# A change to a kernel

A Trainium2 kernel in Tile for eight cores. Each change is traced through the code before it is run; then its result is given, and at the end why.

## The inputs

From the reference program:

~~~python
kernel_name = 'mk_conv_seq_d2_conv_nchw64_06bdce'
~~~

The reference program's inputs, by name, type and shape, before any split over the cores:

~~~text
x: bfloat16 [16, 64, 64, 64]
L0_conv_wq: bfloat16 [64, 64, 1, 1]
L0_conv_q_gamma: bfloat16 [64]
L0_conv_q_beta: bfloat16 [64]
L0_conv_q_mean: bfloat16 [64]
L0_conv_q_var: bfloat16 [64]
L0_conv_wk: bfloat16 [64, 64, 3, 3]
L0_conv_k_gamma: bfloat16 [64]
L0_conv_k_beta: bfloat16 [64]
L0_conv_k_mean: bfloat16 [64]
L0_conv_k_var: bfloat16 [64]
L0_conv_wv: bfloat16 [64, 64, 1, 1]
L0_conv_v_gamma: bfloat16 [64]
L0_conv_v_beta: bfloat16 [64]
L0_conv_v_mean: bfloat16 [64]
L0_conv_v_var: bfloat16 [64]
L0_conv_pos_h: bfloat16 [64, 3, 1]
L0_conv_pos_w: bfloat16 [64, 1, 3]
L0_conv_o_gamma: bfloat16 [64]
L0_conv_o_beta: bfloat16 [64]
L0_conv_o_mean: bfloat16 [64]
L0_conv_o_var: bfloat16 [64]
L1_conv_Wg: bfloat16 [32, 64]
L1_conv_bg: bfloat16 [32]
L1_conv_Wt: bfloat16 [32, 64]
L1_conv_bt: bfloat16 [32]
L1_conv_Wp: bfloat16 [32, 64]
L1_conv_bp: bfloat16 [32]
L1_conv_Ww: bfloat16 [64, 32]
L1_conv_bw: bfloat16 [64]
~~~

## The kernel

This version passes the check below.

~~~python
import ml_dtypes
import numpy as np
import concourse.bass as bass
import concourse.tile as tile
from concourse import mybir
BF = mybir.dt.bfloat16
F32 = mybir.dt.float32
ACT = mybir.ActivationFunctionType
ALU = mybir.AluOpType
AX = mybir.AxisListType
SHIFT = 24.0
EPS = 1e-5
def input_shard_spec():
    return {"x": (("core_a", "core_b", "hbm"), None, None, None)}
TL = [0, 1, 2, 3, 5, 6, 7, 8]
POOL_PV = (2, 8)
def _consts():
    ident = np.eye(128, dtype=np.float32)
    p = np.arange(128)
    ih = np.arange(16)
    m16 = ((p[:, None] // 64 == ih[None, :] // 8) & ((p[:, None] % 64) // 8 == ih[None, :] % 8)).astype(np.float32)
    z = np.zeros((128, 136), np.float32)
    z[p, 7 + 8 * (p % 16)] = 1.0
    sab = np.zeros((128, 2, 32), np.float32)
    sab[:, 0, :16] = m16
    sab[:, 1, 16:] = m16
    dsel = np.zeros((128, 2), np.float32)
    dsel[32, 0] = 1.0
    dsel[96, 1] = 1.0
    return np.concatenate([ident, m16, z, sab.reshape(128, 64), dsel], axis=1)
def kernel(tc, ins, outs):
    nc = tc.nc
    out = outs[0]
    g = {k.replace("L0_conv_", "").replace("L1_conv_", ""): v for k, v in ins.items()}
    cst_np = _consts()
    NCST = cst_np.shape[1]
    cst_d = nc.inline_tensor(cst_np.astype(ml_dtypes.bfloat16), name="consts")
    with (
        tc.sbuf_pool(name="cst", bufs=1) as cp,
        tc.sbuf_pool(name="big", bufs=1) as bp,
        tc.sbuf_pool(name="work", bufs=2) as wp,
        tc.sbuf_pool(name="pp", bufs=6) as ppool,
        tc.tile_pool(name="dr", bufs=1, space=bass.MemoryType.DRAM) as dp,
        nc.allow_low_precision(reason="bf16 attention weights"),
    ):
        x_sb = bp.tile([128, 4096], BF, name="x_sb")
        xsrc = g["x"].rearrange("b c h w -> (b c) (h w)")
        cst = cp.tile([128, NCST], BF, name="cst")
        wk_n = cp.tile([64, 64, 9], BF, name="wk_n")
        wqv_n = cp.tile([64, 2, 64], BF, name="wqv_n")
        par = cp.tile([32, 128], BF, name="par")
        wl = cp.tile([96, 64], BF, name="wl")
        wwn = cp.tile([64, 128], BF, name="wwn")
        nc.vector.memset(par[:], 0.0)
        nc.vector.memset(wwn[:], 0.0)
        names = [n + s for n in "qkvo" for s in ("_var", "_gamma", "_beta", "_mean")]
        def pload(eng, r, src, rep, n):
            eng.dma_start(
                out=par[r : r + 1, :].rearrange("p (r c) -> p r c", r=rep)[:, :, 0:n],
                in_=src.unsqueeze(0).unsqueeze(0).broadcast_to([1, rep, n]),
            )
        nc.scalar.dma_start(out=cst[:], in_=cst_d[:, :])
        nc.sync.dma_start(out=wk_n[:], in_=g["wk"].rearrange("o i a b -> o i (a b)"))
        for r, nm in enumerate(names):
            pload(nc.gpsimd if r % 4 < 2 else nc.sync, r, g[nm][:], 2, 64)
        for k, nm in enumerate(("wq", "wv")):
            nc.scalar.dma_start(out=wqv_n[:, k, :], in_=g[nm].rearrange("o i a b -> o (i a b)"))
        for k in range(4):
            nc.sync.dma_start(out=x_sb[:, 1024 * k : 1024 * k + 1024], in_=xsrc[:, 1024 * k : 1024 * k + 1024])
        pload(nc.gpsimd, 16, g["bt"][:], 4, 32)
        pload(nc.gpsimd, 17, g["bw"][:], 2, 64)
        pload(nc.gpsimd, 24, g["bg"][:], 2, 32)
        for k, nm in enumerate(("pos_h", "pos_w")):
            srcT = g[nm].rearrange("c a b -> (a b) c")
            for r in range(2):
                nc.sync.dma_start(out=par[18 + 3 * k : 21 + 3 * k, 64 * r : 64 * r + 64], in_=srcT)
        for k, nm in enumerate(("Wt", "Wp", "Wg")):
            nc.sync.dma_start(out=wl[32 * k : 32 * k + 32, :], in_=g[nm][:, :])
        nc.sync.dma_start(out=wwn[:, 0:32], in_=g["Ww"][:, :])
        ident = cst[:, 0:128]
        m16 = cst[:, 128:144]
        zsel = cst[:, 144:280]
        sab = cst[:, 280:344].rearrange("p (a k) -> p a k", a=2)
        dsel = cst[:, 344:346]
        kE = bp.tile([128, 66, 66], BF, name="kE")
        vE = bp.tile([128, 66, 66], BF, name="vE")
        kO = bp.tile([128, 66, 64], BF, name="kO")
        vO = bp.tile([128, 66, 64], BF, name="vO")
        for t in (kE, vE):
            nc.vector.memset(t[:, 0, :], 0.0)
            nc.vector.memset(t[:, 65, :], 0.0)
            nc.vector.memset(t[:, 1:65, 0:1], 0.0)
            nc.vector.memset(t[:, 1:65, 65:66], 0.0)
        for t in (kO, vO):
            nc.vector.memset(t[:, 0, :], 0.0)
            nc.vector.memset(t[:, 65, :], 0.0)
        q = [bp.tile([128, 512], BF, name=f"q{c}") for c in range(8)]
        xm = [bp.tile([128, 512], BF, name=f"xm{c}") for c in range(8)]
        th = [bp.tile([128, 512], BF, name=f"th{c}") for c in range(8)]
        fi = [bp.tile([128, 512], BF, name=f"fi{c}") for c in range(8)]
        gt = [bp.tile([128, 4, 2, 64], BF, name=f"gt{c}") for c in range(8)]
        rdall = bp.tile([128, 8, 64], BF, name="rdall")
        for c in range(8):
            nc.gpsimd.memset(gt[c][:, :, :, 32:64], 0.0)
            nc.gpsimd.memset(gt[c][:, :, :, 32:33], 1.0)
        with (
            tc.psum_pool(name="l0", bufs=2) as l0p,
            tc.psum_pool(name="acc", bufs=2) as accp,
            tc.psum_pool(name="fp", bufs=2) as fpool,
        ):
            prm_ps = l0p.tile([128, 32], BF, tag="l0", name="prm_ps")
            nc.tensor.transpose(prm_ps[:], par[:], ident[:32, :32])
            prm = cp.tile([128, 32], F32, name="prm")
            nc.vector.tensor_copy(prm[:], prm_ps[:])
            pv4 = prm[:, 0:16].rearrange("p (n s) -> p n s", s=4)
            sd = cp.tile([128, 4], F32, name="sd")
            inv = cp.tile([128, 4], F32, name="inv")
            bia = cp.tile([128, 4], F32, name="bia")
            nc.vector.tensor_scalar(sd[:], pv4[:, :, 0], EPS, None, ALU.add)
            nc.scalar.activation(sd[:], sd[:], ACT.Sqrt)
            nc.vector.reciprocal(inv[:], sd[:])
            nc.vector.tensor_tensor(inv[:], inv[:], pv4[:, :, 1], ALU.mult)
            nc.vector.tensor_tensor(bia[:], inv[:], pv4[:, :, 3], ALU.mult)
            nc.vector.tensor_tensor(bia[:], pv4[:, :, 2], bia[:], ALU.subtract)
            nc.vector.tensor_tensor(inv[:, 2:3], inv[:, 2:3], inv[:, 3:4], ALU.mult)
            nc.vector.tensor_tensor(bia[:, 2:3], bia[:, 2:3], inv[:, 3:4], ALU.mult)
            wsc = cp.tile([64, 11, 2, 64], BF, name="wsc")
            wT = cp.tile([128, 11, 128], BF, name="wT")
            nc.gpsimd.memset(wT[:], 0.0)
            for r in range(2):
                nc.vector.tensor_scalar(wsc[:, 0:9, r, :], wk_n[:].rearrange("p c t -> p t c"), inv[0:64, 1:2], None, ALU.mult)
            nc.vector.tensor_scalar(wsc[:, 9], wqv_n[:, 0, :].unsqueeze(1).broadcast_to([64, 2, 64]), inv[0:64, 0:1], None, ALU.mult)
            nc.vector.tensor_scalar(wsc[:, 10], wqv_n[:, 1, :].unsqueeze(1).broadcast_to([64, 2, 64]), inv[0:64, 2:3], None, ALU.mult)
            for a, n in ((0, 6), (6, 5)):
                tp = l0p.tile([128, 8, 64], BF, tag="l0", name="tp")
                for k in range(n):
                    nc.tensor.transpose(tp[:, k, :], wsc[:, a + k].rearrange("p r c -> p (r c)"), ident[:64, :64])
                for i in range(2):
                    sl = slice(64 * i, 64 * i + 64)
                    nc.vector.tensor_copy(wT[sl, a : a + n, sl], tp[sl, :n, :])
            pos = cp.tile([128, 3, 3], F32, name="pos")
            posw = cp.tile([128, 9, 16], BF, name="posw")
            nc.vector.tensor_tensor(pos[:], prm[:, 18:21].unsqueeze(2).broadcast_to([128, 3, 3]), prm[:, 21:24].unsqueeze(1).broadcast_to([128, 3, 3]), ALU.add)
            nc.vector.tensor_tensor(posw[:], pos[:].rearrange("p a b -> p (a b)").unsqueeze(2).broadcast_to([128, 9, 16]), m16.unsqueeze(1).broadcast_to([128, 9, 16]), ALU.mult)
            posu = cp.tile([128, 8, 16], BF, name="posu")
            nc.vector.tensor_copy(posu[:, 0:4, :], posw[:, 0:4, :])
            nc.vector.tensor_copy(posu[:, 4:8, :], posw[:, 5:9, :])
            wld = cp.tile([96, 2, 64], BF, name="wld")
            wpr = cp.tile([128, 4, 128], BF, name="wpr")
            nc.gpsimd.memset(wpr[:], 0.0)
            nc.vector.tensor_copy(wld[:], wl[:].unsqueeze(1).broadcast_to([96, 2, 64]))
            nc.vector.tensor_copy(wwn[:, 64:96], wwn[:, 0:32])
            tp = l0p.tile([128, 8, 64], BF, tag="l0", name="tp")
            tpf = tp[:].rearrange("p a b -> p (a b)")
            nc.tensor.transpose(tpf[:, 0:96], wld[:].rearrange("p r c -> p (r c)"), ident[:96, :96])
            nc.tensor.transpose(tpf[:, 128:192], wwn[:], ident[:64, :64])
            for i in range(2):
                sl = slice(64 * i, 64 * i + 64)
                for k in range(2):
                    nc.vector.tensor_copy(
                        wpr[sl, k, sl].rearrange("p (r d) -> p r d", r=2), tpf[sl, 32 * k : 32 * k + 32].unsqueeze(1).broadcast_to([64, 2, 32])
                    )
                nc.vector.tensor_copy(wpr[sl, 2, 32 * i : 32 * i + 32], tpf[sl, 64:96])
                nc.vector.tensor_copy(wpr[sl, 3, sl], tpf[sl, 128:192])
            wtT, wpT, wgT, wwT = (wpr[:, k, :] for k in range(4))
            bgc = cp.tile([128, 1], BF, name="bgc")
            bwv = cp.tile([128, 1], F32, name="bwv")
            nc.vector.tensor_copy(bgc[:], prm[:, 24:25])
            bps = l0p.tile([128, 1], F32, tag="l0", name="bps")
            nc.tensor.matmul(bps[:], wwT, bgc[:], start=True, stop=True)
            nc.vector.tensor_tensor(bwv[:], bps[:], prm[:, 17:18], ALU.add)
            nsh = cp.tile([128, 1], F32, name="nsh")
            nc.vector.memset(nsh[:], -SHIFT)
            x3 = x_sb[:].rearrange("p (h w) -> p h w", w=64)
            def conv(c):
                r0 = 8 * c
                xs = x_sb[:, 512 * c : 512 * c + 512]
                kp = l0p.tile([128, 8, 64], F32, tag="l0", name="kp")
                order = [(1, 1)] + [(a, b) for a in range(3) for b in range(3) if (a, b) != (1, 1)]
                for n, (a, b) in enumerate(order):
                    lo, hi = r0 + a - 1, r0 + a + 7
                    o0 = max(0, -lo)
                    o1 = 8 - max(0, hi - 64)
                    c0, c1 = (1, 64) if b == 0 else ((0, 63) if b == 2 else (0, 64))
                    nc.tensor.matmul(
                        kp[:, o0:o1, c0:c1], wT[:, a * 3 + b, :], x3[:, lo + o0 : lo + o1, c0 + b - 1 : c1 + b - 1],
                        start=(n == 0), stop=(n == 8),
                    )
                nc.vector.tensor_scalar(kE[:, r0 + 1 : r0 + 9, 1:65], kp[:], bia[:, 1:2], 0.0, ALU.add, ALU.max)
                nc.gpsimd.tensor_copy(kO[:, r0 + 1 : r0 + 9, :], kE[:, r0 + 1 : r0 + 9, 1:65])
                qp = l0p.tile([128, 512], F32, tag="l0", name="qp")
                nc.tensor.matmul(qp[:], wT[:, 9, :], xs, start=True, stop=True)
                nc.vector.tensor_scalar(q[c][:], qp[:], bia[:, 0:1], 0.0, ALU.add, ALU.max)
                vp = l0p.tile([128, 8, 64], F32, tag="l0", name="vp")
                nc.tensor.matmul(vp[:], wT[:, 10, :], xs, start=True, stop=True)
                nc.scalar.activation(vE[:, r0 + 1 : r0 + 9, 1:65], vp[:], ACT.Identity, bias=bia[:, 2:3])
                nc.gpsimd.tensor_copy(vO[:, r0 + 1 : r0 + 9, :], vE[:, r0 + 1 : r0 + 9, 1:65])
            def win3(E, O, r0, dx, dy0=0, ndy=3):
                src = O if dx == 1 else E
                c0 = 0 if dx != 2 else 2
                v = src[:, r0 + dy0 : r0 + dy0 + 8, c0 : c0 + 64]
                rs = v.ap[1][0]
                return bass.AP(v.tensor, v.offset, [list(v.ap[0]), [rs, ndy], [rs, 8], [1, 64]])
            st = {}
            def logit(c):
                r0 = 8 * c
                qk = wp.tile([128, 9, 512], BF, name="qk")
                qk5 = qk[:].rearrange("p (a b) (h w) -> p a b h w", b=3, w=64)
                q3 = q[c][:].rearrange("p (h w) -> p h w", w=64).unsqueeze(1).broadcast_to([128, 3, 8, 64])
                for dx in range(3):
                    nc.vector.tensor_tensor(qk5[:, :, dx], win3(kE, kO, r0, dx), q3, ALU.mult)
                lg = l0p.tile([128, 512], F32, tag="l0", name="lg")
                for r in range(4):
                    nc.tensor.matmul(lg[32 * r : 32 * r + 32, :], posu[:, 2 * r : 2 * r + 2, :].rearrange("p a b -> p (a b)"), q[c][:], start=True, stop=False, skip_group_check=True, tile_position=(0, 32 * r))
                for b in range(2):
                    for r in range(4):
                        nc.tensor.matmul(lg[32 * r : 32 * r + 32, :], sab[:, b, :], qk[:, TL[2 * r + b], :], start=False, stop=(b == 1), skip_group_check=True, tile_position=(0, 32 * r))
                l4 = l0p.tile([16, 512], F32, tag="l0", name="l4")
                nc.tensor.matmul(l4[:], posw[:, 4, :], q[c][:], start=True, stop=False)
                nc.tensor.matmul(l4[:], m16, qk[:, 4, :], start=False, stop=True)
                P8 = wp.tile([128, 512], BF, name="P8")
                P1 = wp.tile([16, 512], BF, name="P1")
                nc.scalar.activation(P8[:], lg[:], ACT.Exp, bias=nsh[:])
                nc.scalar.activation(P1[:], l4[:], ACT.Exp, bias=nsh[:16, :])
                pd = dp.tile([10, 16, 512], BF, name=f"pd{c}")
                nc.sync.dma_start(out=pd[0:4].rearrange("t g n -> (t g) n"), in_=P8[0:64, :])
                nc.sync.dma_start(out=pd[5:9].rearrange("t g n -> (t g) n"), in_=P8[64:128, :])
                nc.sync.dma_start(out=pd[4], in_=P1[:])
                ab = wp.tile([128, 10, 512], BF, name="ab")
                den = l0p.tile([128, 64], F32, tag="l0", name="den")
                for s in range(8):
                    nc.tensor.matmul(den[:], zsel[:, 7 - s : 135 - s], P8[:, 64 * s : 64 * s + 64], start=(s == 0), stop=False)
                for s in range(8):
                    nc.tensor.matmul(den[:], zsel[0:16, 7 - s : 135 - s], P1[:, 64 * s : 64 * s + 64], start=False, stop=(s == 7))
                nc.vector.reciprocal(rdall[:, c, :], den[:])
                nc.sync.dma_start(out=pd[9].rearrange("g (s n) -> (g s) n", s=8), in_=rdall[:, c, :])
                abf = ab[:].rearrange("(g c) t n -> c g t n", c=8)
                for k in range(8):
                    nc.sync.dma_start(out=abf[k], in_=pd[:].rearrange("t g n -> g t n"))
                st[c] = (ab, ab[:, 9, :])
            def pvs(c):
                r0 = 8 * c
                ab, rb = st[c]
                ab5 = ab[:, 0:9, :].rearrange("p (a b) (h w) -> p a b h w", b=3, w=64)
                for t in POOL_PV:
                    dy, dx = divmod(t, 3)
                    nc.gpsimd.tensor_tensor(ab5[:, dy : dy + 1, dx], win3(vE, vO, r0, dx, dy, 1), ab5[:, dy : dy + 1, dx], ALU.mult)
                for dx in range(3):
                    dys = [dy for dy in range(3) if dy * 3 + dx not in POOL_PV]
                    d0, nd = dys[0], len(dys)
                    nc.vector.tensor_tensor(ab5[:, d0 : d0 + nd, dx], win3(vE, vO, r0, dx, d0, nd), ab5[:, d0 : d0 + nd, dx], ALU.mult)
                sm = l0p.tile([128, 512], F32, tag="l0", name="sm")
                ts_ = [t for t in (0, 3, 6, 1, 4, 7, 2, 5, 8) if t not in POOL_PV] + list(POOL_PV)
                for n, t in enumerate(ts_):
                    nc.tensor.matmul(sm[:], ident, ab[:, t, :], start=(n == 0), stop=(n == 8))
                xr = wp.tile([128, 512], F32, name="xr")
                nc.vector.tensor_tensor(xr[:], sm[:], rb, ALU.mult)
                nc.vector.tensor_scalar(xm[c][:], xr[:], bia[:, 3:4], 0.0, ALU.add, ALU.max)
            def proj(c):
                tps = l0p.tile([128, 512], F32, tag="l0", name="tps")
                nc.tensor.matmul(tps[:], wtT, xm[c][:], start=True, stop=True)
                nc.vector.tensor_scalar(th[c][:], tps[:], prm[:, 16:17], None, ALU.add)
                fps = l0p.tile([128, 512], F32, tag="l0", name="fps")
                nc.tensor.matmul(fps[:], wpT, xm[c][:], start=True, stop=True)
                nc.vector.tensor_copy(fi[c][:], fps[:])
                gp = l0p.tile([128, 4, 2, 32], F32, tag="l0", name="gp")
                for m in range(4):
                    nc.tensor.matmul(gp[:, m].rearrange("p a b -> p (a b)"), xm[c][:, 128 * m : 128 * m + 128], wgT[:, 0:64], start=True, stop=True)
                nc.vector.tensor_copy(gt[c][:, :, :, 0:32], gp[:])
            acc = {}
            pend = []
            def av(s):
                j, c, pr, Ps, first, last = s
                for k in range(2):
                    for i in range(2):
                        m = 2 * pr + k
                        nc.tensor.matmul(
                            acc[j][64 * i : 64 * i + 64, :], gt[c][:, m, i, :], Ps[i][:, k, :],
                            start=(first and m == 0), stop=(last and m == 3), skip_group_check=True,
                        )
            def step(j, c, pr, first, last):
                if first and pr == 0:
                    acc[j] = accp.tile([128, 512], F32, tag="acc", name="acc")
                Ps = []
                for i in range(2):
                    ft = fpool.tile([128, 2, 512], F32, tag="f", name="ft")
                    for k in range(2):
                        m = 2 * pr + k
                        rg = slice(32 * (2 * i + k), 32 * (2 * i + k) + 32)
                        nc.tensor.matmul(ft[:, k, :], fi[c][rg, 128 * m : 128 * m + 128], th[j][rg, :], start=True, stop=True)
                    pt = ppool.tile([128, 2, 512], BF, tag="p", name="pt")
                    nc.scalar.activation(pt[:], ft[:], ACT.Exp)
                    Ps.append(pt)
                pend.append((j, c, pr, Ps, first, last))
                if len(pend) > 1:
                    av(pend.pop(0))
            def flush():
                while pend:
                    av(pend.pop(0))
            def epi(j):
                Y = wp.tile([128, 512], BF, name="Y")
                nc.vector.tensor_copy(Y[:], acc[j][:])
                dps = l0p.tile([128, 4, 2], F32, tag="l0", name="dps")
                wps = l0p.tile([128, 4, 128], F32, tag="l0", name="wps")
                for m in range(4):
                    nc.tensor.matmul(dps[:, m, :], Y[:, 128 * m : 128 * m + 128], dsel, start=True, stop=True)
                    nc.tensor.matmul(wps[:, m, :], Y[:, 128 * m : 128 * m + 128], wwT, start=True, stop=True)
                rec = wp.tile([128, 4, 2], F32, name="rec")
                nc.vector.reciprocal(rec[:], dps[:])
                yT = wp.tile([128, 4, 2, 64], BF, name="yT")
                nc.vector.tensor_tensor(yT[:], wps[:].rearrange("p m (i o) -> p m i o", i=2), rec[:].unsqueeze(3).broadcast_to([128, 4, 2, 64]), ALU.mult)
                fin = l0p.tile([128, 512], F32, tag="l0", name="fin")
                nc.tensor.matmul(fin[:], ident, xm[j][:], start=True, stop=False)
                for m in range(4):
                    nc.tensor.matmul(fin[:, 128 * m : 128 * m + 128], yT[:, m].rearrange("p i o -> p (i o)"), ident, start=False, stop=(m == 3))
                yo = wp.tile([128, 512], BF, name="yo")
                nc.vector.tensor_scalar(yo[:], fin[:], bwv[:, 0:1], None, ALU.add)
                every = wp.tile([128, 8, 512], BF, name="every")
                with tc.collective(replica_groups=[list(range(8))], shared_outs=[every[:]], sems=1) as cc:
                    (recv,) = cc.sems
                    cc.remote_dma_broadcast_einops(every[:], yo[:], remote_sem=recv, repeat="R p f -> S p R f")
                    cc.wait_inc(recv, 16, acquire=[every[:]])
                nc.sync.dma_start(
                    out=out.rearrange("(r i) c h w -> (i c) r (h w)", i=2)[:, :, 512 * j : 512 * j + 512], in_=every[:]
                )
            for n in range(-3, 10):
                if 0 <= n < 8:
                    pvs(n)
                    proj(n)
                if 0 <= n + 1 < 8:
                    logit(n + 1)
                if 0 <= n + 3 < 8:
                    conv(n + 3)
                c = n - 1
                if 0 <= c < 8:
                    js = [0, 1] if c != 1 else [1, 0, 1]
                    for pr in range(2):
                        step(0, c, pr, c == 0, c == 7)
                    if c == 1:
                        for pr in range(2):
                            step(1, 0, pr, True, False)
                    if c >= 1:
                        for pr in range(2):
                            step(1, c, pr, False, c == 7)
            flush()
            epi(0)
            for j in range(2, 8):
                for c in range(8):
                    for pr in range(2):
                        step(j, c, pr, c == 0, c == 7)
                    if c == 1:
                        epi(j - 1)
            flush()
            epi(7)
~~~

## The check

Each version is built for the chip and then run in the instruction-level simulator with its race detector on. The run must end, and the outputs must be finite and agree with the reference within bounds. A version can fail by a data race, a semaphore race, a deadlock, NaN or inf, wrong values, a read of memory that it has not written, or a refusal by the build. The simulator fills memory that was never written with NaN and refuses most reads of bytes that still belong to an earlier tile. Tile gives a tile its slot at its first write; tiles of one tag take their slots in the order in which the code first writes them, while other ready work may be reordered; a deadlock over slots is found when the kernel is built.

## Change 1, to the kernel above

~~~diff
--- before.py
+++ after.py
@@ -103,12 +103,14 @@
         for c in range(8):
             nc.gpsimd.memset(gt[c][:, :, :, 32:64], 0.0)
             nc.gpsimd.memset(gt[c][:, :, :, 32:33], 1.0)
-        with (
-            tc.psum_pool(name="l0", bufs=2) as l0p,
-            tc.psum_pool(name="acc", bufs=2) as accp,
-            tc.psum_pool(name="fp", bufs=2) as fpool,
-        ):
-            prm_ps = l0p.tile([128, 32], BF, tag="l0", name="prm_ps")
+        with tc.psum_pool(name="ps", bufs=1) as psp:
+            cnt = {"l0": 0, "f1": 0, "f2": 0, "acc": 0}
+            def bank(b, shape, dtype, name):
+                return psp.tile(shape, dtype, name=name, tag=f"{name}_{b}", offset=2048 * b)
+            def l0t(shape, dtype, name):
+                cnt["l0"] += 1
+                return bank(cnt["l0"] % 2, shape, dtype, name)
+            prm_ps = l0t([128, 32], BF, "prm_ps")
             nc.tensor.transpose(prm_ps[:], par[:], ident[:32, :32])
             prm = cp.tile([128, 32], F32, name="prm")
             nc.vector.tensor_copy(prm[:], prm_ps[:])
@@ -132,7 +134,7 @@
             nc.vector.tensor_scalar(wsc[:, 9], wqv_n[:, 0, :].unsqueeze(1).broadcast_to([64, 2, 64]), inv[0:64, 0:1], None, ALU.mult)
             nc.vector.tensor_scalar(wsc[:, 10], wqv_n[:, 1, :].unsqueeze(1).broadcast_to([64, 2, 64]), inv[0:64, 2:3], None, ALU.mult)
             for a, n in ((0, 6), (6, 5)):
-                tp = l0p.tile([128, 8, 64], BF, tag="l0", name="tp")
+                tp = l0t([128, 8, 64], BF, "tp")
                 for k in range(n):
                     nc.tensor.transpose(tp[:, k, :], wsc[:, a + k].rearrange("p r c -> p (r c)"), ident[:64, :64])
                 for i in range(2):
@@ -150,7 +152,7 @@
             nc.gpsimd.memset(wpr[:], 0.0)
             nc.vector.tensor_copy(wld[:], wl[:].unsqueeze(1).broadcast_to([96, 2, 64]))
             nc.vector.tensor_copy(wwn[:, 64:96], wwn[:, 0:32])
-            tp = l0p.tile([128, 8, 64], BF, tag="l0", name="tp")
+            tp = l0t([128, 8, 64], BF, "tp")
             tpf = tp[:].rearrange("p a b -> p (a b)")
             nc.tensor.transpose(tpf[:, 0:96], wld[:].rearrange("p r c -> p (r c)"), ident[:96, :96])
             nc.tensor.transpose(tpf[:, 128:192], wwn[:], ident[:64, :64])
@@ -166,18 +168,19 @@
             bgc = cp.tile([128, 1], BF, name="bgc")
             bwv = cp.tile([128, 1], F32, name="bwv")
             nc.vector.tensor_copy(bgc[:], prm[:, 24:25])
-            bps = l0p.tile([128, 1], F32, tag="l0", name="bps")
+            bps = l0t([128, 1], F32, "bps")
             nc.tensor.matmul(bps[:], wwT, bgc[:], start=True, stop=True)
             nc.vector.tensor_tensor(bwv[:], bps[:], prm[:, 17:18], ALU.add)
             nsh = cp.tile([128, 1], F32, name="nsh")
             nc.vector.memset(nsh[:], -SHIFT)
             x3 = x_sb[:].rearrange("p (h w) -> p h w", w=64)
-            def conv(c):
-                r0 = 8 * c
-                xs = x_sb[:, 512 * c : 512 * c + 512]
-                kp = l0p.tile([128, 8, 64], F32, tag="l0", name="kp")
+            def convk(c, part):
+                r0 = 8 * c
+                if part == 0:
+                    st["kp"] = l0t([128, 8, 64], F32, "kp")
+                kp = st["kp"]
                 order = [(1, 1)] + [(a, b) for a in range(3) for b in range(3) if (a, b) != (1, 1)]
-                for n, (a, b) in enumerate(order):
+                for n, (a, b) in list(enumerate(order))[5 * part : 5 + 4 * part]:
                     lo, hi = r0 + a - 1, r0 + a + 7
                     o0 = max(0, -lo)
                     o1 = 8 - max(0, hi - 64)
@@ -186,14 +189,28 @@
                         kp[:, o0:o1, c0:c1], wT[:, a * 3 + b, :], x3[:, lo + o0 : lo + o1, c0 + b - 1 : c1 + b - 1],
                         start=(n == 0), stop=(n == 8),
                     )
-                nc.vector.tensor_scalar(kE[:, r0 + 1 : r0 + 9, 1:65], kp[:], bia[:, 1:2], 0.0, ALU.add, ALU.max)
+            def evac_relu(o, i, b, act):
+                if act:
+                    nc.scalar.activation(o, i, ACT.Relu, bias=b)
+                else:
+                    nc.vector.tensor_scalar(o, i, b, 0.0, ALU.add, ALU.max)
+            def convk_ev(c, act):
+                r0 = 8 * c
+                evac_relu(kE[:, r0 + 1 : r0 + 9, 1:65], st["kp"][:], bia[:, 1:2], act)
                 nc.gpsimd.tensor_copy(kO[:, r0 + 1 : r0 + 9, :], kE[:, r0 + 1 : r0 + 9, 1:65])
-                qp = l0p.tile([128, 512], F32, tag="l0", name="qp")
-                nc.tensor.matmul(qp[:], wT[:, 9, :], xs, start=True, stop=True)
-                nc.vector.tensor_scalar(q[c][:], qp[:], bia[:, 0:1], 0.0, ALU.add, ALU.max)
-                vp = l0p.tile([128, 8, 64], F32, tag="l0", name="vp")
-                nc.tensor.matmul(vp[:], wT[:, 10, :], xs, start=True, stop=True)
-                nc.scalar.activation(vE[:, r0 + 1 : r0 + 9, 1:65], vp[:], ACT.Identity, bias=bia[:, 2:3])
+            def convq(c, act):
+                qp = l0t([128, 512], F32, "qp")
+                nc.tensor.matmul(qp[:], wT[:, 9, :], x_sb[:, 512 * c : 512 * c + 512], start=True, stop=True)
+                evac_relu(q[c][:], qp[:], bia[:, 0:1], act)
+            def convv(c, act):
+                r0 = 8 * c
+                vp = l0t([128, 8, 64], F32, "vp")
+                nc.tensor.matmul(vp[:], wT[:, 10, :], x_sb[:, 512 * c : 512 * c + 512], start=True, stop=True)
+                vd = vE[:, r0 + 1 : r0 + 9, 1:65]
+                if act:
+                    nc.scalar.activation(vd, vp[:], ACT.Identity, bias=bia[:, 2:3])
+                else:
+                    nc.vector.tensor_scalar(vd, vp[:], bia[:, 2:3], None, ALU.add)
                 nc.gpsimd.tensor_copy(vO[:, r0 + 1 : r0 + 9, :], vE[:, r0 + 1 : r0 + 9, 1:65])
             def win3(E, O, r0, dx, dy0=0, ndy=3):
                 src = O if dx == 1 else E
@@ -202,22 +219,27 @@
                 rs = v.ap[1][0]
                 return bass.AP(v.tensor, v.offset, [list(v.ap[0]), [rs, ndy], [rs, 8], [1, 64]])
             st = {}
-            def logit(c):
-                r0 = 8 * c
-                qk = wp.tile([128, 9, 512], BF, name="qk")
-                qk5 = qk[:].rearrange("p (a b) (h w) -> p a b h w", b=3, w=64)
+            def qkp(c, dx):
+                r0 = 8 * c
+                if dx == 0:
+                    st["qk", c] = wp.tile([128, 9, 512], BF, name="qk")
+                qk5 = st["qk", c][:].rearrange("p (a b) (h w) -> p a b h w", b=3, w=64)
                 q3 = q[c][:].rearrange("p (h w) -> p h w", w=64).unsqueeze(1).broadcast_to([128, 3, 8, 64])
-                for dx in range(3):
-                    nc.vector.tensor_tensor(qk5[:, :, dx], win3(kE, kO, r0, dx), q3, ALU.mult)
-                lg = l0p.tile([128, 512], F32, tag="l0", name="lg")
+                nc.vector.tensor_tensor(qk5[:, :, dx], win3(kE, kO, r0, dx), q3, ALU.mult)
+            def logits(c):
+                qk = st["qk", c]
+                lg = l0t([128, 512], F32, "lg")
                 for r in range(4):
                     nc.tensor.matmul(lg[32 * r : 32 * r + 32, :], posu[:, 2 * r : 2 * r + 2, :].rearrange("p a b -> p (a b)"), q[c][:], start=True, stop=False, skip_group_check=True, tile_position=(0, 32 * r))
                 for b in range(2):
                     for r in range(4):
                         nc.tensor.matmul(lg[32 * r : 32 * r + 32, :], sab[:, b, :], qk[:, TL[2 * r + b], :], start=False, stop=(b == 1), skip_group_check=True, tile_position=(0, 32 * r))
-                l4 = l0p.tile([16, 512], F32, tag="l0", name="l4")
+                l4 = l0t([16, 512], F32, "l4")
                 nc.tensor.matmul(l4[:], posw[:, 4, :], q[c][:], start=True, stop=False)
                 nc.tensor.matmul(l4[:], m16, qk[:, 4, :], start=False, stop=True)
+                st["lg", c] = lg, l4
+            def lexp(c):
+                lg, l4 = st["lg", c]
                 P8 = wp.tile([128, 512], BF, name="P8")
                 P1 = wp.tile([16, 512], BF, name="P1")
                 nc.scalar.activation(P8[:], lg[:], ACT.Exp, bias=nsh[:])
@@ -226,129 +248,212 @@
                 nc.sync.dma_start(out=pd[0:4].rearrange("t g n -> (t g) n"), in_=P8[0:64, :])
                 nc.sync.dma_start(out=pd[5:9].rearrange("t g n -> (t g) n"), in_=P8[64:128, :])
                 nc.sync.dma_start(out=pd[4], in_=P1[:])
-                ab = wp.tile([128, 10, 512], BF, name="ab")
-                den = l0p.tile([128, 64], F32, tag="l0", name="den")
+                st["P", c] = P8, P1, pd
+            def dens(c):
+                P8, P1, pd = st["P", c]
+                den = l0t([128, 64], F32, "den")
                 for s in range(8):
                     nc.tensor.matmul(den[:], zsel[:, 7 - s : 135 - s], P8[:, 64 * s : 64 * s + 64], start=(s == 0), stop=False)
                 for s in range(8):
                     nc.tensor.matmul(den[:], zsel[0:16, 7 - s : 135 - s], P1[:, 64 * s : 64 * s + 64], start=False, stop=(s == 7))
-                nc.vector.reciprocal(rdall[:, c, :], den[:])
+                st["den", c] = den
+            def recips(c):
+                P8, P1, pd = st["P", c]
+                nc.vector.reciprocal(rdall[:, c, :], st["den", c][:])
                 nc.sync.dma_start(out=pd[9].rearrange("g (s n) -> (g s) n", s=8), in_=rdall[:, c, :])
+                ab = wp.tile([128, 10, 512], BF, name="ab")
                 abf = ab[:].rearrange("(g c) t n -> c g t n", c=8)
                 for k in range(8):
                     nc.sync.dma_start(out=abf[k], in_=pd[:].rearrange("t g n -> g t n"))
-                st[c] = (ab, ab[:, 9, :])
-            def pvs(c):
-                r0 = 8 * c
-                ab, rb = st[c]
-                ab5 = ab[:, 0:9, :].rearrange("p (a b) (h w) -> p a b h w", b=3, w=64)
+                st["ab", c] = ab
+            def pvp(c):
+                r0 = 8 * c
+                ab5 = st["ab", c][:, 0:9, :].rearrange("p (a b) (h w) -> p a b h w", b=3, w=64)
                 for t in POOL_PV:
                     dy, dx = divmod(t, 3)
                     nc.gpsimd.tensor_tensor(ab5[:, dy : dy + 1, dx], win3(vE, vO, r0, dx, dy, 1), ab5[:, dy : dy + 1, dx], ALU.mult)
-                for dx in range(3):
-                    dys = [dy for dy in range(3) if dy * 3 + dx not in POOL_PV]
-                    d0, nd = dys[0], len(dys)
-                    nc.vector.tensor_tensor(ab5[:, d0 : d0 + nd, dx], win3(vE, vO, r0, dx, d0, nd), ab5[:, d0 : d0 + nd, dx], ALU.mult)
-                sm = l0p.tile([128, 512], F32, tag="l0", name="sm")
-                ts_ = [t for t in (0, 3, 6, 1, 4, 7, 2, 5, 8) if t not in POOL_PV] + list(POOL_PV)
-                for n, t in enumerate(ts_):
-                    nc.tensor.matmul(sm[:], ident, ab[:, t, :], start=(n == 0), stop=(n == 8))
+            def pvd(c, dx):
+                r0 = 8 * c
+                ab5 = st["ab", c][:, 0:9, :].rearrange("p (a b) (h w) -> p a b h w", b=3, w=64)
+                dys = [dy for dy in range(3) if dy * 3 + dx not in POOL_PV]
+                d0, nd = dys[0], len(dys)
+                nc.vector.tensor_tensor(ab5[:, d0 : d0 + nd, dx], win3(vE, vO, r0, dx, d0, nd), ab5[:, d0 : d0 + nd, dx], ALU.mult)
+            sord = [t for t in (0, 3, 6, 1, 4, 7, 2, 5, 8) if t not in POOL_PV] + list(POOL_PV)
+            def sig(c, part):
+                if part == 0:
+                    st["sm"] = l0t([128, 512], F32, "sm")
+                for n, t in list(enumerate(sord))[5 * part : 5 + 4 * part]:
+                    nc.tensor.matmul(st["sm"][:], ident, st["ab", c][:, t, :], start=(n == 0), stop=(n == 8))
+            def xout(c):
                 xr = wp.tile([128, 512], F32, name="xr")
-                nc.vector.tensor_tensor(xr[:], sm[:], rb, ALU.mult)
+                nc.vector.tensor_tensor(xr[:], st["sm"][:], st["ab", c][:, 9, :], ALU.mult)
                 nc.vector.tensor_scalar(xm[c][:], xr[:], bia[:, 3:4], 0.0, ALU.add, ALU.max)
-            def proj(c):
-                tps = l0p.tile([128, 512], F32, tag="l0", name="tps")
+            def pth(c):
+                tps = l0t([128, 512], F32, "tps")
                 nc.tensor.matmul(tps[:], wtT, xm[c][:], start=True, stop=True)
                 nc.vector.tensor_scalar(th[c][:], tps[:], prm[:, 16:17], None, ALU.add)
-                fps = l0p.tile([128, 512], F32, tag="l0", name="fps")
+            def pfi(c):
+                fps = l0t([128, 512], F32, "fps")
                 nc.tensor.matmul(fps[:], wpT, xm[c][:], start=True, stop=True)
                 nc.vector.tensor_copy(fi[c][:], fps[:])
-                gp = l0p.tile([128, 4, 2, 32], F32, tag="l0", name="gp")
+            def pgt(c):
+                gp = l0t([128, 4, 2, 32], F32, "gp")
                 for m in range(4):
                     nc.tensor.matmul(gp[:, m].rearrange("p a b -> p (a b)"), xm[c][:, 128 * m : 128 * m + 128], wgT[:, 0:64], start=True, stop=True)
                 nc.vector.tensor_copy(gt[c][:, :, :, 0:32], gp[:])
             acc = {}
             pend = []
-            def av(s):
-                j, c, pr, Ps, first, last = s
-                for k in range(2):
+            def qk_exp(j, c, ms, i, ft, pt):
+                for k, m in enumerate(ms):
+                    rg = slice(32 * (2 * i + m % 2), 32 * (2 * i + m % 2) + 32)
+                    nc.tensor.matmul(ft[:, 512 * k : 512 * k + 512], fi[c][rg, 128 * m : 128 * m + 128], th[j][rg, :], start=True, stop=True)
+                nc.scalar.activation(pt, ft[:], ACT.Exp)
+            def av(u):
+                j, c, ms, Ps = u
+                for k, m in enumerate(ms):
                     for i in range(2):
-                        m = 2 * pr + k
                         nc.tensor.matmul(
-                            acc[j][64 * i : 64 * i + 64, :], gt[c][:, m, i, :], Ps[i][:, k, :],
-                            start=(first and m == 0), stop=(last and m == 3), skip_group_check=True,
+                            acc[j][64 * i : 64 * i + 64, :], gt[c][:, m, i, :], Ps[i][:, 512 * k : 512 * k + 512],
+                            start=(c == 0 and m == 0), stop=(c == 7 and m == 3), skip_group_check=True,
                         )
-            def step(j, c, pr, first, last):
-                if first and pr == 0:
-                    acc[j] = accp.tile([128, 512], F32, tag="acc", name="acc")
+            def unit(j, c, ms):
+                n = len(ms)
+                if j not in acc:
+                    if j < 3:
+                        acc[j] = bank(2 + j, [128, 512], F32, "acc")
+                    else:
+                        acc[j] = bank(2 + (j + 1) % 2, [128, 512], F32, "acc")
                 Ps = []
                 for i in range(2):
-                    ft = fpool.tile([128, 2, 512], F32, tag="f", name="ft")
-                    for k in range(2):
-                        m = 2 * pr + k
-                        rg = slice(32 * (2 * i + k), 32 * (2 * i + k) + 32)
-                        nc.tensor.matmul(ft[:, k, :], fi[c][rg, 128 * m : 128 * m + 128], th[j][rg, :], start=True, stop=True)
-                    pt = ppool.tile([128, 2, 512], BF, tag="p", name="pt")
-                    nc.scalar.activation(pt[:], ft[:], ACT.Exp)
+                    if n == 1:
+                        cnt["f1"] += 1
+                        ft = bank(5 + cnt["f1"] % 3, [128, 512], F32, "ft")
+                    else:
+                        cnt["f2"] += 1
+                        ft = bank(4 + 2 * (cnt["f2"] % 2), [128, 1024], F32, "fw")
+                    pt = ppool.tile([128, 512 * n], BF, tag=f"p{n}", name=f"pt{n}")
+                    qk_exp(j, c, ms, i, ft, pt[:])
                     Ps.append(pt)
-                pend.append((j, c, pr, Ps, first, last))
+                pend.append((j, c, ms, Ps))
                 if len(pend) > 1:
                     av(pend.pop(0))
             def flush():
                 while pend:
                     av(pend.pop(0))
-            def epi(j):
-                Y = wp.tile([128, 512], BF, name="Y")
-                nc.vector.tensor_copy(Y[:], acc[j][:])
-                dps = l0p.tile([128, 4, 2], F32, tag="l0", name="dps")
-                wps = l0p.tile([128, 4, 128], F32, tag="l0", name="wps")
-                for m in range(4):
-                    nc.tensor.matmul(dps[:, m, :], Y[:, 128 * m : 128 * m + 128], dsel, start=True, stop=True)
-                    nc.tensor.matmul(wps[:, m, :], Y[:, 128 * m : 128 * m + 128], wwT, start=True, stop=True)
-                rec = wp.tile([128, 4, 2], F32, name="rec")
-                nc.vector.reciprocal(rec[:], dps[:])
-                yT = wp.tile([128, 4, 2, 64], BF, name="yT")
-                nc.vector.tensor_tensor(yT[:], wps[:].rearrange("p m (i o) -> p m i o", i=2), rec[:].unsqueeze(3).broadcast_to([128, 4, 2, 64]), ALU.mult)
-                fin = l0p.tile([128, 512], F32, tag="l0", name="fin")
-                nc.tensor.matmul(fin[:], ident, xm[j][:], start=True, stop=False)
-                for m in range(4):
-                    nc.tensor.matmul(fin[:, 128 * m : 128 * m + 128], yT[:, m].rearrange("p i o -> p (i o)"), ident, start=False, stop=(m == 3))
-                yo = wp.tile([128, 512], BF, name="yo")
-                nc.vector.tensor_scalar(yo[:], fin[:], bwv[:, 0:1], None, ALU.add)
-                every = wp.tile([128, 8, 512], BF, name="every")
-                with tc.collective(replica_groups=[list(range(8))], shared_outs=[every[:]], sems=1) as cc:
-                    (recv,) = cc.sems
-                    cc.remote_dma_broadcast_einops(every[:], yo[:], remote_sem=recv, repeat="R p f -> S p R f")
-                    cc.wait_inc(recv, 16, acquire=[every[:]])
-                nc.sync.dma_start(
-                    out=out.rearrange("(r i) c h w -> (i c) r (h w)", i=2)[:, :, 512 * j : 512 * j + 512], in_=every[:]
-                )
-            for n in range(-3, 10):
-                if 0 <= n < 8:
-                    pvs(n)
-                    proj(n)
-                if 0 <= n + 1 < 8:
-                    logit(n + 1)
-                if 0 <= n + 3 < 8:
-                    conv(n + 3)
-                c = n - 1
-                if 0 <= c < 8:
-                    js = [0, 1] if c != 1 else [1, 0, 1]
-                    for pr in range(2):
-                        step(0, c, pr, c == 0, c == 7)
-                    if c == 1:
+            def epi_pieces(j):
+                s_ = {}
+                def e1():
+                    s_["Y"] = wp.tile([128, 512], BF, name="Y")
+                    nc.vector.tensor_copy(s_["Y"][:], acc[j][:])
+                def e2():
+                    Y = s_["Y"]
+                    s_["d"] = dps = l0t([128, 4, 2], F32, "dps")
+                    s_["w"] = wps = l0t([128, 4, 128], F32, "wps")
+                    for m in range(4):
+                        nc.tensor.matmul(dps[:, m, :], Y[:, 128 * m : 128 * m + 128], dsel, start=True, stop=True)
+                        nc.tensor.matmul(wps[:, m, :], Y[:, 128 * m : 128 * m + 128], wwT, start=True, stop=True)
+                    rec = wp.tile([128, 4, 2], F32, name="rec")
+                    nc.vector.reciprocal(rec[:], dps[:])
+                    s_["yT"] = yT = wp.tile([128, 4, 2, 64], BF, name="yT")
+                    nc.vector.tensor_tensor(yT[:], wps[:].rearrange("p m (i o) -> p m i o", i=2), rec[:].unsqueeze(3).broadcast_to([128, 4, 2, 64]), ALU.mult)
+                def e3():
+                    yT = s_["yT"]
+                    fin = l0t([128, 512], F32, "fin")
+                    nc.tensor.matmul(fin[:], ident, xm[j][:], start=True, stop=False)
+                    for m in range(4):
+                        nc.tensor.matmul(fin[:, 128 * m : 128 * m + 128], yT[:, m].rearrange("p i o -> p (i o)"), ident, start=False, stop=(m == 3))
+                    yo = wp.tile([128, 512], BF, name="yo")
+                    nc.vector.tensor_scalar(yo[:], fin[:], bwv[:, 0:1], None, ALU.add)
+                    every = wp.tile([128, 8, 512], BF, name="every")
+                    with tc.collective(replica_groups=[list(range(8))], shared_outs=[every[:]], sems=1) as cc:
+                        (recv,) = cc.sems
+                        cc.remote_dma_broadcast_einops(every[:], yo[:], remote_sem=recv, repeat="R p f -> S p R f")
+                        cc.wait_inc(recv, 16, acquire=[every[:]])
+                    nc.sync.dma_start(
+                        out=out.rearrange("(r i) c h w -> (i c) r (h w)", i=2)[:, :, 512 * j : 512 * j + 512], in_=every[:]
+                    )
+                return [e1, e2, e3]
+            E = mybir.EngineType
+            with tc.manual_schedule(engines={E.PE, E.Activation, E.DVE}):
+                queue = []
+                def u():
+                    if queue:
+                        j, c, m = queue.pop(0)
+                        unit(j, c, [m])
+                for n in range(-2, 9):
+                    cv, lo, pv, pj = n + 2, n + 1, n, n - 1
+                    hc, hl, hp, hj = (0 <= z < 8 for z in (cv, lo, pv, pj))
+                    early = n < 1
+                    u()
+                    if hc:
+                        convk(cv, 0)
+                    if hj:
+                        xout(pj)
+                    u()
+                    if hc:
+                        convk(cv, 1)
+                    u()
+                    if hc:
+                        convk_ev(cv, early)
+                    if hj:
+                        pth(pj)
+                    u()
+                    if hj:
+                        pfi(pj)
+                    u()
+                    if hj:
+                        pgt(pj)
+                    if hl:
+                        qkp(lo, 0)
+                    if hj:
+                        js = range(min(pj, 2) + 1)
+                        for j in js:
+                            for c in ([pj] if j < pj or pj > 2 else range(pj + 1)):
+                                queue += [(j, c, m) for m in range(4)]
+                    u()
+                    if hc:
+                        convq(cv, early)
+                    if hl:
+                        qkp(lo, 1)
+                    u()
+                    if hc:
+                        convv(cv, early)
+                    if hl:
+                        qkp(lo, 2)
+                    u()
+                    if hl:
+                        logits(lo)
+                    u()
+                    if hl:
+                        lexp(lo)
+                    if hp:
+                        pvp(pv)
+                        pvd(pv, 0)
+                    u()
+                    if hl:
+                        dens(lo)
+                    if hp:
+                        pvd(pv, 1)
+                    if hl:
+                        recips(lo)
+                    u()
+                    if hp:
+                        pvd(pv, 2)
+                        sig(pv, 0)
+                    u()
+                    if hp:
+                        sig(pv, 1)
+                while queue:
+                    u()
+                flush()
+                todo = epi_pieces(0) + epi_pieces(1) + epi_pieces(2)
+                for j in range(3, 8):
+                    for c in range(8):
                         for pr in range(2):
-                            step(1, 0, pr, True, False)
-                    if c >= 1:
-                        for pr in range(2):
-                            step(1, c, pr, False, c == 7)
-            flush()
-            epi(0)
-            for j in range(2, 8):
-                for c in range(8):
-                    for pr in range(2):
-                        step(j, c, pr, c == 0, c == 7)
-                    if c == 1:
-                        epi(j - 1)
-            flush()
-            epi(7)
+                            unit(j, c, [2 * pr, 2 * pr + 1])
+                            if todo:
+                                todo.pop(0)()
+                    todo += epi_pieces(j)
+                flush()
+                while todo:
+                    todo.pop(0)()
~~~

### Trace

1. Hunks in order.
- Pools `l0`, `acc`, `fp` become one pool `ps`, bufs=1. `bank(b, ...)` gives tag `{name}_{b}` at `offset=2048 * b`; `l0t` alternates banks 1 and 0.
- `prm_ps`, both `tp` sites and `bps` move to `l0t`.
- `conv` splits into `convk` (two parts), `convk_ev`, `convq`, `convv`; the evacuations may run on ScalarE.
- `logit` splits into `qkp`, `logits`, `lexp`, `dens`, `recips`; tiles pass through `st`.
- `pvs` and `proj` split into `pvp`, `pvd`, `sig`, `xout`, `pth`, `pfi`, `pgt`.
- `step` becomes `unit`: `acc` in banks 2, 3, 4 for j<3, then `2 + (j + 1) % 2`; `ft` in banks 5 to 7; `fw` in banks 4-5 or 6-7; tags `p1`, `p2`.
- `epi` becomes three pieces, popped from `todo`.
- The main loops run under `tc.manual_schedule(engines={E.PE, E.Activation, E.DVE})`, so those three engines keep the written order.

2. Are the part slices complete? `[5 * part : 5 + 4 * part]` gives 0:5 for part 0 and 5:9 for part 1. All nine taps run once, with start at n=0 and stop at n=8. The same slice serves `sig`. Closed.

3. Do the two `l0` banks ever need a third live tile? Across an iteration boundary, `sm` is written by `sig(pv, 0)` and `sig(pv, 1)`, and the next iteration writes `kp` in the other bank before `xout(pj)` reads `sm`. That is two live tiles. `convk` part 1 continues `kp` without allocating, and `convk_ev` reads it before `pth` takes the bank that `sm` left. `tps`, `fps`, `gp`, `qp` and `vp` are each evacuated inside their own function. `lg` and `l4` occupy both banks until `lexp` reads them; then `den` and afterwards `sm` follow. No allocation comes between a tile and its last read that would need that tile's bank. Closed.

4. Are the new operands legal? ScalarE Relu reads PSUM and writes SBUF with a per-partition bias. VectorE in `convv` reads one PSUM tensor. GpSimd still touches only SBUF. A `[128, 1024]` fp32 `fw` spans two banks, but each matmul writes 512 columns, one bank, matching the Trainium skill's PSUM page on one matmul output per bank. Closed.

5. Does every name exist before its read? `st["lg", c]`, `st["P", c]`, `st["den", c]`, `st["ab", c]` are set in `logits`, `lexp`, `dens`, `recips`, called in that order with `lo`; `pvp` reads `st["ab", pv]` one iteration later. At n=-1, lo=0: `qkp(0, 0)` needs key rows from chunk 1, and `convk_ev(1)` came earlier in the same iteration. At n=0, `pvd(0, ...)` needs value rows of chunk 1, written at n=-1. Two `qk` and two `ab` slots suffice: `ab` of chunk lo-2 is last read in `xout(pj)`, before `recips(lo)`. Closed.

6. Does the queue cover all units of j=0..2? pj=0 adds j=0, c=0. pj=1 adds j=0 c=1 and j=1 c=0,1. pj=2 adds c=2 for j=0,1 and c=0..2 for j=2. From pj=3 each j gets c=pj. Every j sees c=0..7 in order, so `start=(c == 0 and m == 0)` opens each group and `stop=(c == 7 and m == 3)` ends it. In this phase `acc[0]`, `acc[1]`, `acc[2]` hold banks 2, 3, 4, and `ft` uses `5 + cnt["f1"] % 3`, banks 5, 6, 7. These are disjoint. Closed.

7. SBUF growth: `p1` adds 6 x 1024 bytes. `bp` holds 84,496 bytes, `wp` 69,696, `ppool` 18,432 and `cp` about 10,500, about 183,000 in all, well under 208 KiB. Closed.

8. Phase 2 changes the bank map. `while queue: u()` and `flush()` finish the matmuls of `acc[0..2]`, but none of the three has been read. Their reads are `nc.vector.tensor_copy(s_["Y"][:], acc[j][:])` in `e1`. `todo = epi_pieces(0) + epi_pieces(1) + epi_pieces(2)` places `e1` of j=2 seventh.
First unit, `unit(3, 0, [0, 1])`: `acc[3]` names bank 2 + 4 % 2 = 2. For i=0, `cnt["f2"]` is 1 and `fw` takes bank 4 + 2 = 6, banks 6-7. For i=1, `cnt["f2"]` is 2 and `fw` takes bank 4, banks 4-5. Is bank 4 free? No: `acc[2]` lies there, with its read still ahead in the written program.

9. Can `acc[2]` be released before that `fw` write? Its release depends on all its accessors, including `e1` of j=2.
- TensorE: the i=1 matmuls of the first unit wait for that release.
- VectorE: `e1` of j=2 stands behind `nc.vector.reciprocal(rec[:], dps[:])` of `e2` for j=0, because VectorE is held to the written order.
- That reciprocal needs the `dps` matmuls of `e2` for j=0, which are written after the second unit, hence behind the blocked `fw` matmuls on TensorE, whose order is also held.
The cycle is: `fw_4` matmul, then `acc[2]` release, then the `Y` copy for j=2, then the `dps` reciprocal for j=0, then the `dps` matmul, then back to `fw_4`. It depends on no timing. Reordering is excluded by `manual_schedule` for exactly these engines.

10. Could the overlap instead go through as an overwrite, since the tags `acc_4` and `fw_4` differ? The same pool places `kp_0`, `qp_0` and the other `l0` names over one another at explicit offsets, so ordinary use here depends on slots being held by bytes. Were it let through, `e1` of j=2 would read bytes taken by another tile. This leaves a small doubt about the form of failure, not about failure itself.

11. Remaining places. `acc[3]` is first written by `av` in the second unit, after the first pop ran `e1` for j=0, so bank 2 is released in time. `acc[4]` takes bank 3, whose `e1` for j=1 is fourth. `acc[5]` takes bank 2 again: `e1` for j=3 follows the first unit of j=4, and that unit's `av` finishes j=3. All these close; only bank 4 is taken too early.

12. Forecast: the certain fault is `fw` in banks 4-5 being written while `acc[2]` awaits an epilogue that stands behind it on TensorE and VectorE. A slot wait that can never be met is found when the kernel is built. A stale-tile read is the lesser possibility; a pass would need `acc[2]` read before the first unit of j=3, which no line does.

Verdict before the run: it deadlocks (chance of passing: 3 in 100).

### Result

The version deadlocked.

~~~text
concourse.bass_interp.DeadlockException: Deadlock detected!
Tile fw_2109 (needed by I-2111, InstMatmult from kernel.py::309) is waiting for a slot of tag 'fw_4' of pool 'ps' (bufs=1); live tiles on the bytes of that tag's free slots: acc_1048.
If tiles on the same bytes must be live at the same time, give one of them other bytes, for example with offset= or a larger ring window.
Core 0, ins I-2112, InstMatmult from kernel.py::309 deadlocked waiting for instruction I-2111, InstMatmult from kernel.py::309 to start in instruction I-2112
Core 0, ins I-2113, InstActivation from kernel.py::310 deadlocked waiting for instruction I-2112, InstMatmult from kernel.py::309 to complete in instruction I-2113
Core 0, ins I-2113, InstActivation from kernel.py::310 deadlocked waiting for instruction I-2111, InstMatmult from kernel.py::309 to complete in instruction I-2113
Core 0, ins I-2118, InstMatmult from kernel.py::309 deadlocked waiting for instruction I-2112, InstMatmult from kernel.py::309 to start in instruction I-2118
Core 0, ins I-2120, InstActivation from kernel.py::310 deadlocked waiting for instruction I-2113, InstActivation from kernel.py::310 to start in instruction I-2120
Core 0, ins I-2123, InstMatmult from kernel.py::309 deadlocked waiting for instruction I-2111, Ins
~~~

## Trying a fix

Steps 8 and 9 found it: I-2111 is the `fw_4` matmul waiting for `acc_1048`, which is `acc[2]` in bank 4. Running all three pieces of epilogue 2 before the j=3 loop frees bank 4, and rotates both `Y` slots safely. The message is cut.

~~~diff
--- before.py
+++ after.py
@@ -447,5 +447,7 @@
                     u()
                 flush()
-                todo = epi_pieces(0) + epi_pieces(1) + epi_pieces(2)
+                for piece in epi_pieces(2):
+                    piece()
+                todo = epi_pieces(0) + epi_pieces(1)
                 for j in range(3, 8):
                     for c in range(8):
~~~

The `Y` copy of `acc[2]` now precedes every `fw` write. `e1` for j=0 still follows the first j=3 unit, before the second unit writes `acc[3]` in bank 2; `e1` for j=1 is fourth, long before `acc[4]`. At most one `Y` awaits its reads, and `fin` takes the bank `dps` left. No memory is added. The remaining risk is a value or race fault in the reorganised schedule, which the build failure would have hidden. Chance of passing: 90 in 100.

The patched version passed the check.

The patched version passes, so the order it imposes closes the slot wait, and no second fault shows in the check; it was not run on a chip. It cures the fault by reading `acc[2]` before bank 4 is reused. It gives up interleaving epilogue 2 with the j=3 units, though the wait over bank 4 asks only for the `e1` copy of j=2 to come first. Keeping early `fw` tiles in banks 6-7 until that read is another place to mend, untried.

## Why change 1 failed

The rule, stated by the message, is that a tile cannot take bytes on which another tile is still live. With TensorE and VectorE held to the written order, the last read of the old tile must not stand behind the write that waits for it. Before the change, `acc` had a pool of its own, apart from `fp`, so no `ft` tile could land on an accumulator that was still unread.

On a chip. The build stops while the instructions are being ordered, so no program exists and nothing reaches a chip.

The trace in hindsight. The forecast was right, and by the real cause. Steps 8 and 9 decided it: step 8 counted `cnt["f2"]` to bank 4 on the second wide tile, and step 9 followed the held order back to the same matmul. The result settles the doubt of step 10: bytes are checked across tags, so the tile waits and the overlap does not become a stale read. Step 12 is too strict where it says that a pass would need `acc[2]` read before the first unit of j=3: it is enough that the read comes before the first `fw` tile on bank 4, which is the second wide tile of that unit, and a later first use of bank 4 would allow a later read. `Y` has two slots in `wp`, which limits how many `e1` copies may be moved ahead of their `e2`; the patch moves epilogue 2 as a whole, so no more than one `Y` awaits its reads.

To carry over. When a change fixes PSUM banks by hand and keeps engines in written order, compare each bank's first reuse with the last read of its earlier tile at every phase change. If that read is moved earlier, count the slots of the tile it copies into.
